# A change to a kernel

A Trainium2 kernel in raw Bass. Each change is traced through the code before it is run; then its result is given, and at the end why.

## The inputs

From the reference program:

~~~python
kernel_name = 'mk_audio_tower_d1_tok_audfeat512_r4_f71301'
~~~

The reference program's inputs, by name, type and shape:

~~~text
x: float32 [64, 750, 64]
L0_tok_weight: float32 [128, 192]
L0_tok_bias: float32 [1, 128]
L0_attn_f_in_proj: float32 [512, 128]
L0_attn_f_conv_w: float32 [256, 4]
L0_attn_f_conv_b: float32 [256]
L0_attn_f_x_proj: float32 [40, 256]
L0_attn_f_dt_w: float32 [256, 8]
L0_attn_f_dt_b: float32 [256]
L0_attn_f_A_log: float32 [256, 16]
L0_attn_f_Dv: float32 [256]
L0_attn_f_out_proj: float32 [128, 256]
L0_attn_b_in_proj: float32 [512, 128]
L0_attn_b_conv_w: float32 [256, 4]
L0_attn_b_conv_b: float32 [256]
L0_attn_b_x_proj: float32 [40, 256]
L0_attn_b_dt_w: float32 [256, 8]
L0_attn_b_dt_b: float32 [256]
L0_attn_b_A_log: float32 [256, 16]
L0_attn_b_Dv: float32 [256]
L0_attn_b_out_proj: float32 [128, 256]
L0_attn_ln_g: float32 [128]
L0_attn_ln_b: float32 [128]
L0_ffn_W: float32 [7, 160, 160]
L0_ffn_b: float32 [7, 160]
~~~

## The kernel

This version passes the check below. Parts that the changes do not touch are left out, as marked.

~~~python
from contextlib import ExitStack
import concourse.bass as bass
from concourse import mybir
F32 = mybir.dt.float32
BF16 = mybir.dt.bfloat16
ALU = mybir.AluOpType
ACT = mybir.ActivationFunctionType
SEQS, T, DM = 64, 250, 128
K2 = 96
DI, NS, RANK = 256, 16, 8
TAPS = 4
SC = 2
TC = SC * T
NCH = SEQS // SC
PHASES = 2 * NCH
TP, NT = 125, 4
PAD = TAPS - 1
TW = T + 2 * PAD
PAIRS = NS // 2
UNITS = 2 * PAIRS
TOTAL = PHASES * UNITS
RING = 5
HRING = 5
CRING = 3
WRING = 3
XR = 3 * 2 * NS + RANK
DT0 = 3 * 2 * NS
BANK = 512
UC = BANK + TC
EPS = 1e-5
EXP_SET = 6
SOFTPLUS_SET = 24
DA_AHEAD = 3
LAG = 3
CONV, GATES, XPROJ, BT, SPLIT1, Y0, SPLIT2, Y1, DT, U0, U1, UT0, UT1 = 0, 4, 5, 6, 6, 6, 7, 8, 9, 11, 12, 13, 14
TURN, TAIL0, TAIL1, TOKENS = 10, 11, 14, 15
STATS_Z, POW_Z, NORM_Z = 1, 3, 8
ADD_Z, STATS_Q, POW_Q, NORM_Q = 0, 1, 3, 5
RESIDUAL, STATS_OUT, POW_OUT, NORM_OUT, STORE = 6, 8, 9, 11, 12
W_ACT = {2: [(-2, 4), (-1, 4)], 4: [(0, 2), (1, 2), (2, 2), (3, 2)], 6: [(6, 3), (7, 3), (8, 2)], 7: [(10, 2), (11, 3), (12, 3)]}
W_POOL = {}
TURNED = sorted(list(W_ACT) + list(W_POOL))
def w_ops(table, m, k):
    found = []
    for r in sorted(table):
        for phase, at in ((m, k), (m + 1, k - UNITS)):
            done = 0
            for step, count in table[r]:
                if step == at and phase < PHASES:
                    found += [(phase, r, n) for n in range(done, done + count)]
                done += count
    return found
def w_before(table):
    found = []
    for r in sorted(table):
        done = 0
        for step, count in table[r]:
            if step < 0:
                found += [(0, r, n) for n in range(done, done + count)]
            done += count
    return found
def w_index(m, r):
    return m * len(TURNED) + TURNED.index(r)
def w_count(table, m, r):
    return m * len(table) + sorted(table).index(r) + 1
def b_products(n):
    m, k = divmod(n, UNITS)
    here = [j for j in range(k + 1) if j // 2 not in TURNED]
    return m * 2 * (PAIRS - len(TURNED)) + len(here)
def front_jobs(m):
    ends = [("y", m - 2, 0), ("y", m - 2, 1), ("dt", m, 0)] if m > 1 else [("dt", m, 0)]
    return ([("conv", m, 0), ("conv", m, 1), ("gate", m, 0), ("gate", m, 1), ("xproj", m, 0), ("bt", m, 0),
             ("split", m, 1), ends[0], ("split", m, 2), *ends[1:], ("dt", m, 1)],
            [("ut", m, 0), ("ut", m, 1)])
def all_jobs():
    early, ends = front_jobs(0)
    jobs = [("tokens", 0, 0), ("turn", 0, 0)] + early + ends + [("tokens", 1, 0)]
    for m in range(PHASES):
        i, d = divmod(m, 2)
        early, ends = front_jobs(m + 1) if m + 1 < PHASES else ([("y", m - 1, 0), ("y", m - 1, 1)], [])
        jobs += early
        jobs += [("turn", i + 1, 0)] if d == 0 and i + 1 < NCH else []
        jobs += [("tail", i - 1, 0)] if d == 0 and i > 0 else []
        jobs += ends
        jobs += [("tail", i - 1, 1)] if d == 0 and i > 0 else []
        jobs += [("tokens", i + 2, 0)] if d == 1 and i + 2 < NCH else []
    return jobs + [("y", PHASES - 1, 0), ("y", PHASES - 1, 1), ("tail", NCH - 1, 0), ("tail", NCH - 1, 1)]
JOB = {j: n for n, j in enumerate(all_jobs())}
def bank_of(*j):
    return JOB[j] % 2
def filled_at(*j):
    return JOB[j] + 1
def drained_at(*j):
    return JOB[j] // 2 + 1
def audio_tower_kernel(nc, x_t, tok_w, tok_b, dirs, ln_g, ln_b, eye, eye3, minus_eye, out):
    with ExitStack() as ctx:
        def sb(name, shape, dt=F32):
            return ctx.enter_context(nc.sbuf_tensor(name, shape, dt))
        def sem(name):
            return ctx.enter_context(nc.semaphore(name))
        tokw = sb("tokw", [K2 + 1, 2, DM])
        lng = sb("lng", [TP, DM])
        lnb = sb("lnb", [TP, DM])
        ident = sb("ident", [128, 128])
        eyes = sb("eyes", [K2, 32])
        minus32 = sb("minus32", [K2, 2, K2])
        pick = sb("pick", [K2, NS, 128], BF16)
        minus = sb("minus", [K2, 2, K2], BF16)
        inw = [sb(f"inw{d}", [128, DI]) for d in range(2)]
        convw = [sb(f"convw{d}", [128, TAPS, DI]) for d in range(2)]
        convb = sb("convb", [128, 2, 2])
        xpw = sb("xpw", [128, 2, 2, XR])
        dtw = sb("dtw", [XR, 2, DI])
        dtb = sb("dtb", [128, 2, 2])
# ... lines 115 to 131 left out
        gate = [sb(f"gate{j}", [128, 2, TC]) for j in range(3)]
        delta = [sb(f"delta{j}", [128, 2, TC]) for j in range(2)]
        u = [sb(f"u{j}", [128, 2, TC]) for j in range(2)]
        ut = [sb(f"ut{j}", [TP, NT, DI]) for j in range(2)]
        bt = [sb(f"bt{j}", [TP, NT, NS]) for j in range(2)]
        w = [sb(f"w{j}", [TP, 2, NT, DI]) for j in range(WRING)]
        parts = [sb(f"parts{j}", [K2, TC], BF16) for j in range(2)]
        c_all = sb("c_all", [128, CRING, 2, TC])
        cwb = c_all[:].rearrange("p j n t -> p (j n t)")[:, 0:2 * TAPS * DI].rearrange("p (d k e) -> p d k e", d=2, k=TAPS)
        yts = [sb(f"yts{db}", [TP, NT * 128]) for db in range(2)]
        yg = [sb(f"yg{d}", [128, 2, TC]) for d in range(2)]
        dbl = sb("dbl", [XR, TC])
        da = [sb(f"da{j}", [128, UC]) for j in range(RING)]
# ... lines 145 to 147 left out
        c_rows = [nc.dram_tensor(f"c_rows{j}", (NS, TC), F32, kind="Internal").ap() for j in range(2)]
        g_ps = [ctx.enter_context(nc.psum_tensor(f"g_ps{j}", [128, 2 * BANK], F32)) for j in range(2)]
        y_ps = [ctx.enter_context(nc.psum_tensor(f"y_ps{j}", [128, BANK], F32)) for j in range(2)]
        m_ps = [ctx.enter_context(nc.psum_tensor(f"m_ps{j}", [128, BANK], F32)) for j in range(2)]
        loaded = sem("loaded")
        setup_dve = sem("setup_dve")
# ... lines 154 to 158 left out
        job_filled = sem("job_filled")
        drained = [sem(f"drained{j}") for j in range(2)]
# ... lines 161 to 166 left out
        w_pool = sem("w_pool")
        b_filled = sem("b_filled")
# ... lines 169 to 180 left out
        block = ctx.enter_context(nc.Block())
        out_v = out.rearrange("(c j p) n -> c p j n", j=NT, p=TP)
        x_v = x_t.rearrange("h p (c t) -> c p h t", t=TC)
        xiw = [h[d][:, 0:DI] for d in range(2)]
        loads = [(tokw[0:K2], tok_w.rearrange("h p n -> p h n")), (tokw[K2:K2 + 1, 1, :], tok_b),
                 (lng[:], ln_g.partition_broadcast(TP)), (lnb[:], ln_b.partition_broadcast(TP)),
                 (ident[:], eye), (eyes[:], eye3), (minus32[:], minus_eye)]
        for d, (in_w, conv_w, conv_b, xproj_w, dt_w, dt_b, a_log, d_skip, out_w) in enumerate(dirs):
            loads += [(xiw[d], in_w[:, 0:DI]), (inw[d][:], in_w[:, DI:2 * DI]), (cwb[:, d], conv_w.partition_broadcast(128)), (convb[:, d], conv_b),
                      (xpw[:, d], xproj_w), (dtw[DT0:XR, d], dt_w), (dtb[:, d], dt_b), (a_neg[:, d], a_log),
                      (dskip[:, d], d_skip), (outw[:, d], out_w)]
        LOADED = 16 * len(loads)
        SETUP_DVE = 1 + RING + 2 + 1 + 2 + 2 * TAPS + 1 + 4
        def states(tile):
            return tile[:, 0:TC], tile[:, BANK:UC]
        def paired(tile):
            return tile[:, 0:2 * BANK].rearrange("p (n t) -> p n t", n=2)[:, :, 0:TC]
        def wait_drained(eng, *j):
            eng.wait_ge(drained[bank_of(*j)], drained_at(*j))
        @block.sync
        def _(sp):
            sp.dma_start(xin[0:K2], x_v[0]).then_inc(x_loaded, 16)
            for dst, src in loads:
                sp.dma_start(dst, src).then_inc(loaded, 16)
            def fetch(c):
                sp.wait_ge(job_filled, filled_at("tokens", c - 1, 0))
                sp.dma_start(xin[0:K2], x_v[c]).then_inc(x_loaded, 16)
            def store(c):
                sp.wait_ge(out_ready, c + 1)
                sp.dma_start(out_v[c], out_sb[:]).then_inc(out_stored, 16)
            def write_c(m):
                wait_drained(sp, "xproj", m, 0)
                if m > 1:
                    sp.wait_ge(hc_ready, UNITS * (m - 1))
                sp.dma_start(c_rows[m % 2], dbl[NS:2 * NS, :]).then_inc(c_written, 16)
            def spread_c(pair):
                m, r = divmod(pair, PAIRS)
                if r == 0:
                    sp.wait_ge(c_written, 16 * (m + 1))
                if pair >= CRING:
                    sp.wait_ge(hc_ready, 2 * (pair - CRING) + 2)
                rows = c_rows[m % 2][2 * r:2 * r + 2, :]
                sp.dma_start(c_all[:, pair % CRING], rows.partition_broadcast(128)).then_inc(c_ready[pair % CRING], 16)
# ... lines 224 to 244 left out
        def _(pe):
            pe.wait_ge(loaded, LOADED)
            def bank(*j):
                if JOB[j] >= 2:
                    pe.wait_ge(drained[bank_of(*j)], drained_at(*j) - 1)
                return m_ps[bank_of(*j)]
            def turned(dst, src, rows, first=True, last=True):
                return pe.matmul(dst, src, ident[0:rows, 0:rows], start=first, stop=last, is_transpose=True,
                                 skip_group_check=True)
            def tokens(c):
                pe.wait_ge(x_loaded, 16 * (c + 1))
                m = bank("tokens", c, 0)
                for j in range(NT):
                    for half_k in range(2):
                        rows = K2 + half_k
                        mm = pe.matmul(m[0:TP, j * DM:(j + 1) * DM], xin[0:rows, half_k, j * TP:(j + 1) * TP],
                                       tokw[0:rows, half_k, :], start=half_k == 0, stop=half_k == 1)
                mm.then_inc(job_filled, 1)
            def turn(c):
                pe.wait_ge(z_ready, c + 1)
                m = bank("turn", c, 0)
                for j in range(NT):
                    mm = pe.transpose(m[:, j * TP:(j + 1) * TP], z[c % 3][:, j, :], ident[0:TP, 0:TP])
                mm.then_inc(job_filled, 1)
            def columns(m):
                return m[:, 0:TC].rearrange("p (s t) -> p s t", s=SC)
            def conv(p, db, part):
                d = p % 2
                if part == 0:
                    wait_drained(pe, "turn", p // 2, 0)
                m = bank("conv", p, db)
                for k in range(2 * part, 2 * part + 2):
                    moving = zt[:, :, k:k + T] if d == 0 else zt[:, :, TW - 1 - k:TW - 1 - k - T:-1]
                    mm = pe.matmul(columns(m), convw[d][:, k, db * 128:(db + 1) * 128], moving,
                                   start=k == 0, stop=k == TAPS - 1)
                if part == 1:
                    mm.then_inc(job_filled, 1)
            def gates(p, db):
                d = p % 2
                m = bank("gate", p, db)
                moving = zt[:, :, PAD:PAD + T] if d == 0 else zt[:, :, PAD + T - 1:PAD - 1:-1]
                pe.matmul(columns(m), inw[d][:, db * 128:(db + 1) * 128], moving,
                          start=True, stop=True).then_inc(job_filled, 1)
            def xproj(p):
                m = bank("xproj", p, 0)
                for db in range(2):
                    wait_drained(pe, "conv", p, db)
                    mm = pe.matmul(m[0:XR, 0:TC], xpw[:, p % 2, db, :], xc[p % 3][:, db, :],
                                   start=db == 0, stop=db == 1)
                mm.then_inc(job_filled, 1)
            def split(p, n):
                m = bank("split", p, n)
                pe.matmul(m[0:K2, 0:TC], minus[:, n - 1, :], parts[p % 2][:], start=False, stop=True,
                          skip_group_check=True).then_inc(job_filled, 1)
            def dt_proj(p, db):
                wait_drained(pe, "xproj", p, 0)
                m = bank("dt", p, db)
                pe.matmul(m[:, 0:TC], dtw[DT0:XR, p % 2, db * 128:(db + 1) * 128], dbl[DT0:XR, :],
                          start=True, stop=True).then_inc(job_filled, 1)
            def turn_b(p):
                wait_drained(pe, "xproj", p, 0)
                m = bank("bt", p, 0)
                for j in range(NT):
                    mm = turned(m[0:TP, j * NS:(j + 1) * NS], dbl[0:NS, j * TP:(j + 1) * TP], NS)
                mm.then_inc(job_filled, 1)
            def turn_u(p, db):
                pe.wait_ge(u_ready, 2 * p + db + 1)
                m = bank("ut", p, db)
                for j in range(NT):
                    mm = turned(m[0:TP, j * 128:(j + 1) * 128], u[p % 2][:, db, j * TP:(j + 1) * TP], 128)
                mm.then_inc(job_filled, 1)
            def y_back(p, db):
                m = bank("y", p, db)
                pe.matmul(m[:, 0:TC], skipw[:, p % 2, db, :], xc[p % 3][:, db, :], start=True, stop=False,
                          skip_group_check=True)
                pe.wait_ge(yt_ready, 2 * p + db + 1)
                for j in range(NT):
                    mm = turned(m[:, j * TP:(j + 1) * TP], yts[db][:, j * 128:(j + 1) * 128], TP, first=False,
                                last=j == NT - 1)
                mm.then_inc(job_filled, 1)
            def out_proj(c, part):
                for n in range(4):
                    wait_drained(pe, "y", 2 * c + n // 2, n % 2)
                m = bank("tail", c, part)
                for j in range(2):
                    at = (2 * part + j) * TP
                    for n in range(4):
                        mm = pe.matmul(m[0:TP, j * DM:(j + 1) * DM], yg[n // 2][:, n % 2, at:at + TP],
                                       outw[:, n // 2, n % 2, :], start=n == 0, stop=n == 3)
                mm.then_inc(job_filled, 1)
            def fill_g(n):
                p, k = divmod(n, UNITS)
# ... lines 337 to 339 left out
                g = g_ps[n % 2]
                if r in TURNED:
                    if r in W_ACT:
                        pe.wait_ge(w_act, w_count(W_ACT, p, r))
                    else:
                        pe.wait_ge(w_pool, w_count(W_POOL, p, r))
                    src = w[w_index(p, r) % WRING]
                    for e in range(2):
                        for j in range(NT):
                            at = e * BANK + j * TP
                            mm = turned(g[:, at:at + TP], src[:, e, j, db * 128:(db + 1) * 128], TP)
                    mm.then_inc(b_filled, 1)
                else:
                    if k <= 1:
                        wait_drained(pe, "split", p, 2)
                    pe.matmul(g[:, 0:TC], pick[:, 2 * r, :], parts[p % 2][:], start=True, stop=True)
                    pe.matmul(g[:, BANK:UC], pick[:, 2 * r + 1, :], parts[p % 2][:],
                              start=True, stop=True).then_inc(b_filled, 1)
            def add_up(n):
                p, k = divmod(n, UNITS)
                r, db = divmod(k, 2)
                if r == 0 and p > 0:
                    pe.wait_ge(yt_ready, 2 * (p - 1) + db + 1)
                pe.wait_ge(hc_ready, n + 1)
                for e in range(2):
                    for j in range(NT):
                        mm = turned(y_ps[db][0:TP, j * 128:(j + 1) * 128], states(h[n % HRING])[e][:, j * TP:(j + 1) * TP], 128,
                                    first=r == 0 and e == 0 and j == 0, last=r == PAIRS - 1 and e == 1)
                mm.then_inc(summed, 1)
            pe.wait_ge(setup_dve, SETUP_DVE)
            tokens(0)
            turn(0)
            for db in range(2):
                conv(0, db, 0)
                conv(0, db, 1)
            gates(0, 0)
            gates(0, 1)
            xproj(0)
            turn_b(0)
            split(0, 1)
            dt_proj(0, 0)
            split(0, 2)
            dt_proj(0, 1)
            turn_u(0, 0)
            turn_u(0, 1)
            tokens(1)
            fill_g(0)
            for m in range(PHASES):
                i, d = divmod(m, 2)
                front, more = m + 1 < PHASES, d == 0 and i + 1 < NCH
                for k in range(UNITS):
# ... lines 391 to 393 left out
                    if front:
                        if CONV <= k < CONV + 4:
                            conv(m + 1, (k - CONV) // 2, (k - CONV) % 2)
                        if k == GATES:
                            gates(m + 1, 0)
                            gates(m + 1, 1)
                        if k == XPROJ:
                            xproj(m + 1)
                        if k == BT:
                            turn_b(m + 1)
                        if k == SPLIT1:
                            split(m + 1, 1)
                    if m > 0 and k == Y0:
                        y_back(m - 1, 0)
                    if m == 0 and k == Y0:
                        dt_proj(1, 0)
                    if front and k == SPLIT2:
                        split(m + 1, 2)
                    if m > 0 and k == Y1:
                        y_back(m - 1, 1)
                    if front and k == DT:
                        if m > 0:
                            dt_proj(m + 1, 0)
                        dt_proj(m + 1, 1)
                    if more and k == TURN:
                        turn(i + 1)
                    if d == 0 and i > 0 and k == TAIL0:
                        out_proj(i - 1, 0)
                    if front:
                        if k == UT0:
                            turn_u(m + 1, 0)
                        if k == UT1:
                            turn_u(m + 1, 1)
                    if d == 0 and i > 0 and k == TAIL1:
                        out_proj(i - 1, 1)
                    if d == 1 and i + 2 < NCH and k == TOKENS:
                        tokens(i + 2)
                    if n >= LAG:
                        add_up(n - LAG)
            for n in range(TOTAL - LAG, TOTAL):
# ... lines 434 to 439 left out
        def _(act):
            act.wait_ge(loaded, LOADED)
            act.activation(a_neg[:], a_neg[:], ACT.Exp).then_inc(setup_act, 1)
            def bank(*j):
                act.wait_ge(job_filled, filled_at(*j))
                return m_ps[bank_of(*j)]
            def tokens(c):
                if c >= 3:
                    act.wait_ge(h1_ready, c - 2)
                m = bank("tokens", c, 0)
                act.activation(h0[c % 3][:].rearrange("p j n -> p (j n)"), m[0:TP, :],
                               ACT.Copy).then_inc(drained[bank_of("tokens", c, 0)], 1)
            def norm_z(c):
                act.wait_ge(ln_ready[0], c + 1)
                if c >= 3:
                    act.wait_ge(s_ready, c - 2)
                for j in range(NT):
                    op = act.activation(z[c % 3][:, j, :], h0[c % 3][:, j, :], ACT.Identity,
                                        bias=shift[:, 0, j:j + 1],
                                        scale=rstd[:, 0, j:j + 1])
                op.then_inc(z_ready, 1)
            def zt_copy(c):
                m = bank("turn", c, 0)
                act.activation(zt[:, :, PAD:PAD + T], m[:, 0:TC].rearrange("p (s t) -> p s t", s=SC),
                               ACT.Copy).then_inc(drained[bank_of("turn", c, 0)], 1)
            def silus(p):
                d = p % 2
                if p >= 3:
                    act.wait_ge(job_filled, filled_at("y", p - 3, 1))
                    act.wait_ge(u_ready, 2 * (p - 3) + 2)
                for db in range(2):
                    m = bank("conv", p, db)
                    act.activation(xc[p % 3][:, db, :], m[:, 0:TC], ACT.Silu,
                                   bias=convb[:, d, db:db + 1]).then_inc(drained[bank_of("conv", p, db)], 1)
            def gates(p, db):
                if p >= 3:
                    wait_drained(act, "y", p - 3, db)
                m = bank("gate", p, db)
                act.activation(gate[p % 3][:, db, :], m[:, 0:TC],
                               ACT.Silu).then_inc(drained[bank_of("gate", p, db)], 1)
            def xproj(p):
                if p > 0:
                    act.wait_ge(job_filled, filled_at("bt", p - 1, 0))
                    act.wait_ge(c_written, 16 * p)
                if p > 1:
                    act.wait_ge(b_filled, UNITS * (p - 1))
                m = bank("xproj", p, 0)
                act.activation(dbl[:], m[0:XR, 0:TC], ACT.Copy)
                act.activation(parts[p % 2][:], m[0:K2, 0:TC],
                               ACT.Copy).then_inc(drained[bank_of("xproj", p, 0)], 1)
            def split(p, n):
                m = bank("split", p, n)
                act.activation(parts[p % 2][:], m[0:K2, 0:TC], ACT.Copy).then_inc(drained[bank_of("split", p, n)], 1)
            def softplus(p, db):
                if p > 1:
                    act.wait_ge(u_ready, 2 * (p - 2) + db + 1)
                m = bank("dt", p, db)
                act.activation(delta[p % 2][:, db, :], m[:, 0:TC], ACT.Softplus,
                               bias=dtb[:, p % 2, db:db + 1]).then_inc(drained[bank_of("dt", p, db)], 1)
            def bt_copy(p):
                if p > 1 and W_POOL:
                    act.wait_ge(w_pool, len(W_POOL) * (p - 1))
                m = bank("bt", p, 0)
                act.activation(bt[p % 2][:].rearrange("p j n -> p (j n)"), m[0:TP, 0:NT * NS],
                               ACT.Copy).then_inc(drained[bank_of("bt", p, 0)], 1)
            def ut_copy(p, db):
                m = bank("ut", p, db)
                act.activation(ut[p % 2][:, :, db * 128:(db + 1) * 128],
                               m[0:TP, :].rearrange("p (j e) -> p j e", j=NT),
                               ACT.Copy).then_inc(drained[bank_of("ut", p, db)], 1)
            def make_w(p, r, n):
                e, j = divmod(n, NT)
                if n == 0:
                    wait_drained(act, "bt", p, 0)
                    wait_drained(act, "ut", p, 1)
                    if w_index(p, r) >= WRING:
                        q, v = divmod(w_index(p, r) - WRING, len(TURNED))
                        act.wait_ge(b_filled, UNITS * q + 2 * TURNED[v] + 2)
                op = act.activation(w[w_index(p, r) % WRING][:, e, j, :], ut[p % 2][:, j, :], ACT.Copy,
                                    scale=bt[p % 2][:, j, 2 * r + e:2 * r + e + 1])
                if n == 2 * NT - 1:
                    op.then_inc(w_act, 1)
            def yt_copy(p, db):
                act.wait_ge(summed, UNITS * p + UNITS - 1 + db)
                if p > 0:
                    act.wait_ge(job_filled, filled_at("y", p - 1, db))
                act.activation(yts[db][:], y_ps[db][0:TP, :], ACT.Copy).then_inc(yt_ready, 1)
            def out_half(c, part):
                if c > 0:
                    act.wait_ge(out_ready, c)
                m = bank("tail", c, part)
                act.activation(s[:, 2 * part:2 * part + 2, :].rearrange("p j n -> p (j n)"), m[0:TP, 0:2 * DM],
                               ACT.Copy, scale=0.5).then_inc(drained[bank_of("tail", c, part)], 1)
            def norm_q(c):
                act.wait_ge(ln_ready[1], c + 1)
                for j in range(NT):
                    op = act.activation(s[:, j, :], s[:, j, :], ACT.Identity, bias=shift[:, 1, j:j + 1],
                                        scale=rstd[:, 1, j:j + 1])
                op.then_inc(q_ready, 1)
            def norm_out(c):
                if c > 0:
                    act.wait_ge(out_stored, 16 * c)
                act.wait_ge(ln_ready[2], c + 1)
                for j in range(NT):
                    op = act.activation(out_sb[:, j, :], s[:, j, :], ACT.Identity, bias=shift[:, 2, j:j + 1],
                                        scale=gain[:, j:j + 1])
                op.then_inc(out_ready, 1)
            def load_set(which):
                act.add_instruction(mybir.InstLoadActFuncSet(name=nc.get_next_instruction_name(),
                                                             act_func_set_id=which, ins=[], outs=[]))
            def decay(n):
                p, k = divmod(n, UNITS)
                r, db = divmod(k, 2)
                if r == 0:
                    wait_drained(act, "dt", p, db)
                if n >= RING:
                    act.wait_ge(scanned, n - (RING - 1))
                steps = delta[p % 2][:, db, :].rearrange("p (s t) -> p s t", s=SC)[:, :, 1:T]
                for j in range(2):
                    op = act.activation(states(da[n % RING])[j].rearrange("p (s t) -> p s t", s=SC)[:, :, 1:T], steps, ACT.Exp,
                                        scale=a_neg[:, p % 2, db, 2 * r + j:2 * r + j + 1])
                op.then_inc(da_ready, 1)
            act.wait_ge(setup_dve, SETUP_DVE)
            tokens(0)
            norm_z(0)
            zt_copy(0)
            silus(0)
            gates(0, 0)
            gates(0, 1)
            xproj(0)
            bt_copy(0)
            split(0, 1)
            load_set(SOFTPLUS_SET)
            softplus(0, 0)
            split(0, 2)
            softplus(0, 1)
            load_set(EXP_SET)
            for n in range(DA_AHEAD):
                decay(n)
            ut_copy(0, 0)
            ut_copy(0, 1)
            tokens(1)
            for op in w_before(W_ACT):
                make_w(*op)
            for m in range(PHASES):
                i, d = divmod(m, 2)
                front, more = m + 1 < PHASES, d == 0 and i + 1 < NCH
                for k in range(UNITS):
# ... lines 588 to 592 left out
                    if front:
                        if k == GATES:
                            silus(m + 1)
                            gates(m + 1, 0)
                            gates(m + 1, 1)
                            load_set(EXP_SET)
                        if k == XPROJ:
                            xproj(m + 1)
                        if k == BT:
                            bt_copy(m + 1)
                        if k == SPLIT1:
                            split(m + 1, 1)
                        if k == SPLIT2:
                            split(m + 1, 2)
                        if k == DT:
                            load_set(SOFTPLUS_SET)
                            softplus(m + 1, 0)
                            softplus(m + 1, 1)
                            load_set(EXP_SET)
                    if more and k == NORM_Z:
                        norm_z(i + 1)
                    if more and k == TURN:
                        zt_copy(i + 1)
                    if d == 0 and i > 0 and k == TAIL0:
                        out_half(i - 1, 0)
                    if front:
                        if k == UT0:
                            ut_copy(m + 1, 0)
                        if k == UT1:
                            ut_copy(m + 1, 1)
                    if d == 0 and i > 0 and k == TAIL1:
                        out_half(i - 1, 1)
                    for op in w_ops(W_ACT, m, k):
                        make_w(*op)
                    if d == 1 and i + 2 < NCH and k == TOKENS:
                        tokens(i + 2)
                    if d == 1 and i > 0:
# ... lines 630 to 640 left out
        def _(pool):
            pool.memset(half[:], -0.5).then_inc(setup_pool, 1)
            pool.wait_ge(loaded, LOADED)
            def spread(row):
                return row[:].unsqueeze(1).broadcast_to([TP, NT, DM])
            def power(n, c):
                pool.wait_ge(ln_step[n], 2 * c + 2)
                pool.tensor_scalar(minus_mean[:, n, :], meanvar[:, n, :, 0], -1.0, None, ALU.mult)
                pool.tensor_scalar(vareps[:, n, :], meanvar[:, n, :, 1], EPS, None, ALU.add).then_inc(ln_pow[n], 1)
                pool.wait_ge(ln_pow[n], 2 * c + 1)
                pool.tensor_tensor(rstd[:, n, :], vareps[:, n, :], half[:], ALU.pow).then_inc(ln_pow[n], 1)
                pool.wait_ge(ln_pow[n], 2 * c + 2)
                if n == 2:
                    pool.tensor_scalar(gain[:], rstd[:, n, :], 1.0, None, ALU.add)
                pool.tensor_tensor(shift[:, n, :], minus_mean[:, n, :], rstd[:, n, :],
                                   ALU.mult).then_inc(ln_ready[n], 1)
            def make_u(p, db):
                wait_drained(pool, "dt", p, db)
                if p > 1:
                    pool.wait_ge(dbx_ready, b_products(UNITS * (p - 1) - 1))
                    pool.wait_ge(job_filled, filled_at("ut", p - 2, db))
                pool.tensor_tensor(u[p % 2][:, db, :], delta[p % 2][:, db, :], xc[p % 3][:, db, :],
                                   ALU.mult).then_inc(u_ready, 1)
            def make_w(p, r, n):
                e, j = divmod(n, NT)
                if n == 0:
                    wait_drained(pool, "bt", p, 0)
                    wait_drained(pool, "ut", p, 0)
                    wait_drained(pool, "ut", p, 1)
                    if w_index(p, r) >= WRING:
                        q, v = divmod(w_index(p, r) - WRING, len(TURNED))
                        pool.wait_ge(b_filled, UNITS * q + 2 * TURNED[v] + 2)
                op = pool.tensor_scalar(w[w_index(p, r) % WRING][:, e, j, :], ut[p % 2][:, j, :],
                                        bt[p % 2][:, j, 2 * r + e:2 * r + e + 1], None, ALU.mult)
                if n == 2 * NT - 1:
                    op.then_inc(w_pool, 1)
            def times_c(n):
                pair = n // 2
                pool.wait_ge(c_ready[pair % CRING], 16 * (pair // CRING + 1))
                pool.wait_ge(scanned, n + 1)
                hc = paired(h[n % HRING])
                pool.tensor_tensor(hc, hc, c_all[:, pair % CRING], ALU.mult).then_inc(hc_ready, 1)
            def add_z(c):
                wait_drained(pool, "tail", c, 0)
                wait_drained(pool, "tail", c, 1)
                pool.tensor_tensor(s[:], s[:], z[c % 3][:], ALU.add).then_inc(s_ready, 1)
            def residual(c):
                pool.wait_ge(q_ready, c + 1)
                pool.tensor_tensor(s[:], s[:], spread(lng), ALU.mult).then_inc(h1_step, 1)
                pool.wait_ge(h1_step, 2 * c + 1)
                pool.tensor_tensor(s[:], s[:], spread(lnb), ALU.add).then_inc(h1_step, 1)
                pool.wait_ge(h1_step, 2 * c + 2)
                pool.tensor_tensor(s[:], s[:], h0[c % 3][:], ALU.add).then_inc(h1_ready, 1)
# ... lines 694 to 729 left out
        def _(dve):
            dve.memset(zt[:], 0.0).then_inc(setup_dve, 1)
            for j in range(RING):
                dve.memset(da[j][:], 0.0).then_inc(setup_dve, 1)
            for j in range(2):
                dve.memset(g_ps[j][:, TC:BANK], 0.0).then_inc(setup_dve, 1)
            dve.memset(xin[K2:K2 + 1, :, :], 1.0).then_inc(setup_dve, 1)
            dve.wait_ge(loaded, LOADED)
            dve.tensor_copy(pick[:], eyes[:, 0:NS].unsqueeze(2).broadcast_to([K2, NS, 128])).then_inc(setup_dve, 1)
            dve.tensor_copy(minus[:], minus32[:]).then_inc(setup_dve, 1)
            for d in range(2):
                for k in range(TAPS):
                    dve.tensor_tensor(convw[d][:, k, :], xiw[d], cwb[:, d, k, :],
                                      ALU.mult).then_inc(setup_dve, 1)
                for db in range(2):
                    dve.tensor_scalar(skipw[:, d, db, :], ident[:], dskip[:, d, db:db + 1], None,
                                      ALU.mult).then_inc(setup_dve, 1)
            dve.wait_ge(setup_act, 1)
            dve.tensor_scalar(a_neg[:], a_neg[:], -1.0, None, ALU.mult).then_inc(setup_dve, 1)
            def statistics(n, src, c):
                for j in range(NT):
                    op = dve.bn_stats(stats[:, n, j, :], src[:, j, :])
                op.then_inc(ln_step[n], 1)
                dve.wait_ge(ln_step[n], 2 * c + 1)
                for j in range(NT):
                    op = dve.bn_aggr(meanvar[:, n, j, :], stats[:, n, j, :])
                op.then_inc(ln_step[n], 1)
            def times_b(n):
                p, k = divmod(n, UNITS)
                r, db = divmod(k, 2)
                dve.wait_ge(u_ready, 2 * p + db + 1)
                dve.wait_ge(b_filled, n + 1)
                g = paired(g_ps[n % 2])
                dve.tensor_tensor(g, u[p % 2][:, db, :].unsqueeze(1).broadcast_to([128, 2, TC]), g,
                                  ALU.mult).then_inc(dbx_ready, 1)
            def scan(n):
                p, k = divmod(n, UNITS)
                dve.wait_ge(da_ready, n + 1)
                if n >= HRING:
                    dve.wait_ge(summed, n - (HRING - 1))
                if k // 2 in TURNED:
                    dve.wait_ge(b_filled, n + 1)
                else:
                    dve.wait_ge(dbx_ready, b_products(n))
                dve.tensor_tensor_scan(h[n % HRING][:, 0:UC], da[n % RING][:], g_ps[n % 2][:, 0:UC], 0.0,
                                       ALU.mult, ALU.add).then_inc(scanned, 1)
            def gated(p, db):
                d = p % 2
                wait_drained(dve, "gate", p, db)
                dve.wait_ge(job_filled, filled_at("y", p, db))
                if p > 1:
                    dve.wait_ge(job_filled, filled_at("tail", p // 2 - 1, 1))
                dst = yg[d][:, db, :].rearrange("p (s t) -> p s t", s=SC)
                dst = dst if d == 0 else dst[:, :, ::-1]
                y = m_ps[bank_of("y", p, db)][:, 0:TC]
                dve.tensor_tensor(dst, gate[p % 3][:, db, :].rearrange("p (s t) -> p s t", s=SC),
                                  y.rearrange("p (s t) -> p s t", s=SC),
                                  ALU.mult).then_inc(drained[bank_of("y", p, db)], 1)
            wait_drained(dve, "tokens", 0, 0)
            statistics(0, h0[0], 0)
            for m in range(PHASES):
                i, d = divmod(m, 2)
                more = d == 0 and i + 1 < NCH
                for k in range(UNITS):
                    n = UNITS * m + k
                    if m > 0 and k in (Y0 + 1, Y1 + 1):
                        gated(m - 1, 0 if k == Y0 + 1 else 1)
                    if (k // 2) not in TURNED:
                        times_b(n)
                    scan(n)
                    if more and k == STATS_Z:
                        wait_drained(dve, "tokens", i + 1, 0)
                        dve.wait_ge(z_ready, i + 1)
# ... lines 803 to 819 left out
def kernel(x, L0_tok_weight, L0_tok_bias, L0_attn_ln_g, L0_attn_ln_b, L0_ffn_W, L0_ffn_b, **attn):
# ... lines 821 to 825 left out
    def given(name, a):
        arrays[name] = np.ascontiguousarray(a)
        return nc.dram_tensor(name, arrays[name].shape, mybir.dt.from_np(arrays[name].dtype), kind="ExternalInput").ap()
    def halves(a):
        return np.moveaxis(np.asarray(a).reshape(2, 128, *np.asarray(a).shape[1:]), 0, 1)
# ... lines 831 to 838 left out
        rows = np.concatenate([bc_rows, bc_rows, bc_rows, dt_rows])
# ... lines 840 to 845 left out
    eye = given("eye", np.eye(128, dtype=np.float32))
    eye3 = given("eye3", np.tile(np.eye(32, dtype=np.float32), (3, 1)))
    minus = np.zeros((K2, 2, K2), np.float32)
# ... lines 849 to 851 left out
    minus_eye = given("minus_eye", minus)
    out = nc.dram_tensor("out", (SEQS * T, DM), F32, kind="ExternalOutput").ap()
# ... lines 854 to 857 left out
~~~

## The check

Each version is built for the chip and then run in the instruction-level simulator with its race detector on. The run must end, and the outputs must be finite and agree with the reference within bounds. A version can fail by a data race, a semaphore race, a deadlock, NaN or inf, wrong values, a read of memory that it has not written, or a refusal by the build. The simulator fills memory that was never written with NaN and refuses most reads of bytes that still belong to an earlier tile.

## Change 1, to the kernel above

~~~diff
--- before.py
+++ after.py
@@ -2,7 +2,6 @@
 import concourse.bass as bass
 from concourse import mybir
 F32 = mybir.dt.float32
-BF16 = mybir.dt.bfloat16
 ALU = mybir.AluOpType
 ACT = mybir.ActivationFunctionType
 SEQS, T, DM = 64, 250, 128
@@ -32,13 +31,13 @@
 SOFTPLUS_SET = 24
 DA_AHEAD = 3
 LAG = 3
-CONV, GATES, XPROJ, BT, SPLIT1, Y0, SPLIT2, Y1, DT, U0, U1, UT0, UT1 = 0, 4, 5, 6, 6, 6, 7, 8, 9, 11, 12, 13, 14
-TURN, TAIL0, TAIL1, TOKENS = 10, 11, 14, 15
+CONV, GATES, XPROJ, DT, SOFTPLUS, BT, Y0, Y1, U0, U1, UT0, UT1 = 0, 4, 5, 7, 8, 8, 9, 10, 10, 11, 12, 13
+TURN, TAIL0, TAIL1, TOKENS = 13, 13, 14, 15
 STATS_Z, POW_Z, NORM_Z = 1, 3, 8
 ADD_Z, STATS_Q, POW_Q, NORM_Q = 0, 1, 3, 5
 RESIDUAL, STATS_OUT, POW_OUT, NORM_OUT, STORE = 6, 8, 9, 11, 12
-W_ACT = {2: [(-2, 4), (-1, 4)], 4: [(0, 2), (1, 2), (2, 2), (3, 2)], 6: [(6, 3), (7, 3), (8, 2)], 7: [(10, 2), (11, 3), (12, 3)]}
-W_POOL = {}
+W_ACT = {2: [(-2, 4), (-1, 4)], 5: [(0, 2), (1, 2), (2, 2), (3, 2)], 6: [(5, 3), (6, 3), (7, 2)], 7: [(9, 2), (10, 2), (11, 2), (12, 2)]}
+W_POOL = {3: [(0, 1), (2, 1)]}
 TURNED = sorted(list(W_ACT) + list(W_POOL))
 def w_ops(table, m, k):
     found = []
@@ -68,21 +67,18 @@
     here = [j for j in range(k + 1) if j // 2 not in TURNED]
     return m * 2 * (PAIRS - len(TURNED)) + len(here)
 def front_jobs(m):
-    ends = [("y", m - 2, 0), ("y", m - 2, 1), ("dt", m, 0)] if m > 1 else [("dt", m, 0)]
-    return ([("conv", m, 0), ("conv", m, 1), ("gate", m, 0), ("gate", m, 1), ("xproj", m, 0), ("bt", m, 0),
-             ("split", m, 1), ends[0], ("split", m, 2), *ends[1:], ("dt", m, 1)],
-            [("ut", m, 0), ("ut", m, 1)])
+    ends = [("y", m - 2, 0), ("y", m - 2, 1)] if m > 1 else []
+    return ([("conv", m, 0), ("conv", m, 1), ("gate", m, 0), ("gate", m, 1), ("xproj", m, 0),
+             ("dt", m, 0), ("dt", m, 1), ("bt", m, 0)] + ends, [("ut", m, 0), ("ut", m, 1)])
 def all_jobs():
     early, ends = front_jobs(0)
     jobs = [("tokens", 0, 0), ("turn", 0, 0)] + early + ends + [("tokens", 1, 0)]
     for m in range(PHASES):
         i, d = divmod(m, 2)
         early, ends = front_jobs(m + 1) if m + 1 < PHASES else ([("y", m - 1, 0), ("y", m - 1, 1)], [])
-        jobs += early
+        jobs += early + ends
         jobs += [("turn", i + 1, 0)] if d == 0 and i + 1 < NCH else []
-        jobs += [("tail", i - 1, 0)] if d == 0 and i > 0 else []
-        jobs += ends
-        jobs += [("tail", i - 1, 1)] if d == 0 and i > 0 else []
+        jobs += [("tail", i - 1, 0), ("tail", i - 1, 1)] if d == 0 and i > 0 else []
         jobs += [("tokens", i + 2, 0)] if d == 1 and i + 2 < NCH else []
     return jobs + [("y", PHASES - 1, 0), ("y", PHASES - 1, 1), ("tail", NCH - 1, 0), ("tail", NCH - 1, 1)]
 JOB = {j: n for n, j in enumerate(all_jobs())}
@@ -102,10 +98,6 @@
         lng = sb("lng", [TP, DM])
         lnb = sb("lnb", [TP, DM])
         ident = sb("ident", [128, 128])
-        eyes = sb("eyes", [K2, 32])
-        minus32 = sb("minus32", [K2, 2, K2])
-        pick = sb("pick", [K2, NS, 128], BF16)
-        minus = sb("minus", [K2, 2, K2], BF16)
         inw = [sb(f"inw{d}", [128, DI]) for d in range(2)]
         convw = [sb(f"convw{d}", [128, TAPS, DI]) for d in range(2)]
         convb = sb("convb", [128, 2, 2])
@@ -135,7 +127,6 @@
         ut = [sb(f"ut{j}", [TP, NT, DI]) for j in range(2)]
         bt = [sb(f"bt{j}", [TP, NT, NS]) for j in range(2)]
         w = [sb(f"w{j}", [TP, 2, NT, DI]) for j in range(WRING)]
-        parts = [sb(f"parts{j}", [K2, TC], BF16) for j in range(2)]
         c_all = sb("c_all", [128, CRING, 2, TC])
         cwb = c_all[:].rearrange("p j n t -> p (j n t)")[:, 0:2 * TAPS * DI].rearrange("p (d k e) -> p d k e", d=2, k=TAPS)
         yts = [sb(f"yts{db}", [TP, NT * 128]) for db in range(2)]
@@ -184,13 +175,13 @@
         xiw = [h[d][:, 0:DI] for d in range(2)]
         loads = [(tokw[0:K2], tok_w.rearrange("h p n -> p h n")), (tokw[K2:K2 + 1, 1, :], tok_b),
                  (lng[:], ln_g.partition_broadcast(TP)), (lnb[:], ln_b.partition_broadcast(TP)),
-                 (ident[:], eye), (eyes[:], eye3), (minus32[:], minus_eye)]
+                 (ident[:], eye)]
         for d, (in_w, conv_w, conv_b, xproj_w, dt_w, dt_b, a_log, d_skip, out_w) in enumerate(dirs):
             loads += [(xiw[d], in_w[:, 0:DI]), (inw[d][:], in_w[:, DI:2 * DI]), (cwb[:, d], conv_w.partition_broadcast(128)), (convb[:, d], conv_b),
                       (xpw[:, d], xproj_w), (dtw[DT0:XR, d], dt_w), (dtb[:, d], dt_b), (a_neg[:, d], a_log),
                       (dskip[:, d], d_skip), (outw[:, d], out_w)]
         LOADED = 16 * len(loads)
-        SETUP_DVE = 1 + RING + 2 + 1 + 2 + 2 * TAPS + 1 + 4
+        SETUP_DVE = 1 + RING + 2 + 1 + 2 * TAPS + 1 + 4
         def states(tile):
             return tile[:, 0:TC], tile[:, BANK:UC]
         def paired(tile):
@@ -292,10 +283,6 @@
                     mm = pe.matmul(m[0:XR, 0:TC], xpw[:, p % 2, db, :], xc[p % 3][:, db, :],
                                    start=db == 0, stop=db == 1)
                 mm.then_inc(job_filled, 1)
-            def split(p, n):
-                m = bank("split", p, n)
-                pe.matmul(m[0:K2, 0:TC], minus[:, n - 1, :], parts[p % 2][:], start=False, stop=True,
-                          skip_group_check=True).then_inc(job_filled, 1)
             def dt_proj(p, db):
                 wait_drained(pe, "xproj", p, 0)
                 m = bank("dt", p, db)
@@ -343,18 +330,17 @@
                         pe.wait_ge(w_act, w_count(W_ACT, p, r))
                     else:
                         pe.wait_ge(w_pool, w_count(W_POOL, p, r))
-                    src = w[w_index(p, r) % WRING]
-                    for e in range(2):
-                        for j in range(NT):
-                            at = e * BANK + j * TP
-                            mm = turned(g[:, at:at + TP], src[:, e, j, db * 128:(db + 1) * 128], TP)
-                    mm.then_inc(b_filled, 1)
-                else:
-                    if k <= 1:
-                        wait_drained(pe, "split", p, 2)
-                    pe.matmul(g[:, 0:TC], pick[:, 2 * r, :], parts[p % 2][:], start=True, stop=True)
-                    pe.matmul(g[:, BANK:UC], pick[:, 2 * r + 1, :], parts[p % 2][:],
-                              start=True, stop=True).then_inc(b_filled, 1)
+                elif k <= 1:
+                    wait_drained(pe, "bt", p, 0)
+                for e in range(2):
+                    for j in range(NT):
+                        if r in TURNED:
+                            rows = w[w_index(p, r) % WRING][:, e, j, db * 128:(db + 1) * 128]
+                        else:
+                            rows = bt[p % 2][:, j, 2 * r + e:2 * r + e + 1].broadcast_to([TP, 128])
+                        at = e * BANK + j * TP
+                        mm = turned(g[:, at:at + TP], rows, TP)
+                mm.then_inc(b_filled, 1)
             def add_up(n):
                 p, k = divmod(n, UNITS)
                 r, db = divmod(k, 2)
@@ -375,11 +361,9 @@
             gates(0, 0)
             gates(0, 1)
             xproj(0)
+            dt_proj(0, 0)
+            dt_proj(0, 1)
             turn_b(0)
-            split(0, 1)
-            dt_proj(0, 0)
-            split(0, 2)
-            dt_proj(0, 1)
             turn_u(0, 0)
             turn_u(0, 1)
             tokens(1)
@@ -399,31 +383,24 @@
                             gates(m + 1, 1)
                         if k == XPROJ:
                             xproj(m + 1)
+                        if k == DT:
+                            dt_proj(m + 1, 0)
+                            dt_proj(m + 1, 1)
                         if k == BT:
                             turn_b(m + 1)
-                        if k == SPLIT1:
-                            split(m + 1, 1)
                     if m > 0 and k == Y0:
                         y_back(m - 1, 0)
-                    if m == 0 and k == Y0:
-                        dt_proj(1, 0)
-                    if front and k == SPLIT2:
-                        split(m + 1, 2)
                     if m > 0 and k == Y1:
                         y_back(m - 1, 1)
-                    if front and k == DT:
-                        if m > 0:
-                            dt_proj(m + 1, 0)
-                        dt_proj(m + 1, 1)
-                    if more and k == TURN:
-                        turn(i + 1)
-                    if d == 0 and i > 0 and k == TAIL0:
-                        out_proj(i - 1, 0)
                     if front:
                         if k == UT0:
                             turn_u(m + 1, 0)
                         if k == UT1:
                             turn_u(m + 1, 1)
+                    if more and k == TURN:
+                        turn(i + 1)
+                    if d == 0 and i > 0 and k == TAIL0:
+                        out_proj(i - 1, 0)
                     if d == 0 and i > 0 and k == TAIL1:
                         out_proj(i - 1, 1)
                     if d == 1 and i + 2 < NCH and k == TOKENS:
@@ -481,15 +458,8 @@
                 if p > 0:
                     act.wait_ge(job_filled, filled_at("bt", p - 1, 0))
                     act.wait_ge(c_written, 16 * p)
-                if p > 1:
-                    act.wait_ge(b_filled, UNITS * (p - 1))
                 m = bank("xproj", p, 0)
-                act.activation(dbl[:], m[0:XR, 0:TC], ACT.Copy)
-                act.activation(parts[p % 2][:], m[0:K2, 0:TC],
-                               ACT.Copy).then_inc(drained[bank_of("xproj", p, 0)], 1)
-            def split(p, n):
-                m = bank("split", p, n)
-                act.activation(parts[p % 2][:], m[0:K2, 0:TC], ACT.Copy).then_inc(drained[bank_of("split", p, n)], 1)
+                act.activation(dbl[:], m[0:XR, 0:TC], ACT.Copy).then_inc(drained[bank_of("xproj", p, 0)], 1)
             def softplus(p, db):
                 if p > 1:
                     act.wait_ge(u_ready, 2 * (p - 2) + db + 1)
@@ -497,8 +467,10 @@
                 act.activation(delta[p % 2][:, db, :], m[:, 0:TC], ACT.Softplus,
                                bias=dtb[:, p % 2, db:db + 1]).then_inc(drained[bank_of("dt", p, db)], 1)
             def bt_copy(p):
-                if p > 1 and W_POOL:
-                    act.wait_ge(w_pool, len(W_POOL) * (p - 1))
+                if p > 1:
+                    act.wait_ge(b_filled, UNITS * (p - 1))
+                    if W_POOL:
+                        act.wait_ge(w_pool, len(W_POOL) * (p - 1))
                 m = bank("bt", p, 0)
                 act.activation(bt[p % 2][:].rearrange("p j n -> p (j n)"), m[0:TP, 0:NT * NS],
                                ACT.Copy).then_inc(drained[bank_of("bt", p, 0)], 1)
@@ -567,15 +539,13 @@
             gates(0, 0)
             gates(0, 1)
             xproj(0)
-            bt_copy(0)
-            split(0, 1)
             load_set(SOFTPLUS_SET)
             softplus(0, 0)
-            split(0, 2)
             softplus(0, 1)
             load_set(EXP_SET)
             for n in range(DA_AHEAD):
                 decay(n)
+            bt_copy(0)
             ut_copy(0, 0)
             ut_copy(0, 1)
             tokens(1)
@@ -598,28 +568,24 @@
                             load_set(EXP_SET)
                         if k == XPROJ:
                             xproj(m + 1)
-                        if k == BT:
-                            bt_copy(m + 1)
-                        if k == SPLIT1:
-                            split(m + 1, 1)
-                        if k == SPLIT2:
-                            split(m + 1, 2)
-                        if k == DT:
+                        if k == SOFTPLUS:
                             load_set(SOFTPLUS_SET)
                             softplus(m + 1, 0)
                             softplus(m + 1, 1)
                             load_set(EXP_SET)
+                        if k == BT:
+                            bt_copy(m + 1)
                     if more and k == NORM_Z:
                         norm_z(i + 1)
-                    if more and k == TURN:
-                        zt_copy(i + 1)
-                    if d == 0 and i > 0 and k == TAIL0:
-                        out_half(i - 1, 0)
                     if front:
                         if k == UT0:
                             ut_copy(m + 1, 0)
                         if k == UT1:
                             ut_copy(m + 1, 1)
+                    if more and k == TURN:
+                        zt_copy(i + 1)
+                    if d == 0 and i > 0 and k == TAIL0:
+                        out_half(i - 1, 0)
                     if d == 0 and i > 0 and k == TAIL1:
                         out_half(i - 1, 1)
                     for op in w_ops(W_ACT, m, k):
@@ -662,7 +628,6 @@
                 pool.tensor_tensor(u[p % 2][:, db, :], delta[p % 2][:, db, :], xc[p % 3][:, db, :],
                                    ALU.mult).then_inc(u_ready, 1)
             def make_w(p, r, n):
-                e, j = divmod(n, NT)
                 if n == 0:
                     wait_drained(pool, "bt", p, 0)
                     wait_drained(pool, "ut", p, 0)
@@ -670,9 +635,9 @@
                     if w_index(p, r) >= WRING:
                         q, v = divmod(w_index(p, r) - WRING, len(TURNED))
                         pool.wait_ge(b_filled, UNITS * q + 2 * TURNED[v] + 2)
-                op = pool.tensor_scalar(w[w_index(p, r) % WRING][:, e, j, :], ut[p % 2][:, j, :],
-                                        bt[p % 2][:, j, 2 * r + e:2 * r + e + 1], None, ALU.mult)
-                if n == 2 * NT - 1:
+                b_cols = bt[p % 2][:, :, 2 * r + n:2 * r + n + 1].broadcast_to([TP, NT, DI])
+                op = pool.tensor_tensor(w[w_index(p, r) % WRING][:, n], ut[p % 2][:], b_cols, ALU.mult)
+                if n == 1:
                     op.then_inc(w_pool, 1)
             def times_c(n):
                 pair = n // 2
@@ -735,8 +700,6 @@
                 dve.memset(g_ps[j][:, TC:BANK], 0.0).then_inc(setup_dve, 1)
             dve.memset(xin[K2:K2 + 1, :, :], 1.0).then_inc(setup_dve, 1)
             dve.wait_ge(loaded, LOADED)
-            dve.tensor_copy(pick[:], eyes[:, 0:NS].unsqueeze(2).broadcast_to([K2, NS, 128])).then_inc(setup_dve, 1)
-            dve.tensor_copy(minus[:], minus32[:]).then_inc(setup_dve, 1)
             for d in range(2):
                 for k in range(TAPS):
                     dve.tensor_tensor(convw[d][:, k, :], xiw[d], cwb[:, d, k, :],
@@ -792,8 +755,8 @@
                 more = d == 0 and i + 1 < NCH
                 for k in range(UNITS):
                     n = UNITS * m + k
-                    if m > 0 and k in (Y0 + 1, Y1 + 1):
-                        gated(m - 1, 0 if k == Y0 + 1 else 1)
+                    if m > 0 and k in (Y0 + 2, Y1 + 2):
+                        gated(m - 1, 0 if k == Y0 + 2 else 1)
                     if (k // 2) not in TURNED:
                         times_b(n)
                     scan(n)
~~~

### Trace

1. The hunks in the diff's order:
 - The import drops `BF16`.
 - The stage constants move: DT 7, SOFTPLUS 8, BT 8, Y0 9, Y1 10, U0/U1 10/11, UT0/UT1 12/13, TURN 13, TAIL0 13. `W_ACT` becomes {2,5,6,7} and `W_POOL` {3}.
 - `front_jobs` and `all_jobs` are reordered, which touches every m_ps bank parity, `job_filled` and `drained`.
 - SBUF tiles `eyes`, `minus32`, `pick`, `minus` and `parts` go, with their loads, and `SETUP_DVE` loses 2.
 - PE: `split` goes. `fill_g` transposes a broadcast `bt` column for unturned pairs. The prologue and loop are reordered.
 - ACT: `xproj` writes only `dbl` and loses a `b_filled` wait. `bt_copy` gains it. The prologue and loop are reordered.
 - Pool: `make_w` becomes two `tensor_tensor` operations.
 - DVE: two setup copies go, and `gated` moves to Y0+2 and Y1+2.

2. Setup counts. `SETUP_DVE` = 1+5+2+1+8+1+4 = 22. The increments are zt 1, da 5, g_ps 2, xin 1, convw 8, skipw 4 and a_neg 1, which is 22. `LOADED` is computed from `len(loads)`. The names list has 12 entries and 12 values. SBUF only shrinks.

3. Job order against PE order. For middle m the table gives conv0, conv1, gate0, gate1, xproj, dt0, dt1, bt, y0, y1, ut0, ut1, then turn and tail0, tail1 (even m) or tokens (odd m). PE issues conv at k=0..3, gates at 4, xproj at 5, dt at 7, bt at 8, y at 9 and 10, ut0 at 12, ut1 at 13, then turn and tail0 in the same k=13 below it, tail1 at 14 and tokens at 15. At m=0 there are no y jobs in either. In the last phase both have only y(m-1). The prologue is tokens, turn, conv, gates, xproj, dt, dt, bt, ut, ut, tokens in both. The orders agree.

4. Drain order. ACT drains silus and gates at 4, xproj at 5, softplus twice and then bt at 8, ut at 12 and 13, turn and tail0 at 13, tail1 at 14, tokens at 15. The ACT prologue also has dt, dt, bt. DVE drains y. Can DVE and ACT increments of one `drained` swap? Job n+2 is filled only after `drained_at(*j) - 1`, so its drain cannot precede job n's. The counts stay exact.

5. Does moving `gated` to k=11 and 12 block PE? ut0 needs y0 drained. PE at k=12 waits for it, while DVE at 11 needs y0 filled (PE k=9) and, from the previous trip, scan(10). Scan(10) needs b_filled 11 and summed 6. If fill_g runs one unit ahead (its call is in a left-out part, but `fill_g(0)` precedes the loop), b_filled 11 comes at PE k=9, and add_up(5) at k=8. ut1 at k=13 needs y1, drained at DVE 12, which needs PE k=10 and scan(11). tail0 at 13 needs the same drain. No cycle appears.

6. Do PE waits at 8, 9 and 10 close on ACT? bt needs dt0 drained, y0 needs dt1, y1 needs bt, and all three drains are in ACT k=8. If ACT takes decay(n+3) first there, decay(11) asks scanned 7, met by scans 0 to 6. `softplus` asks only for u_ready of p-2. These waits point to earlier work.

7. `dbl` reuse. `xproj(p)` waits `filled_at("bt", p - 1, 0)` and `c_written` 16p. Readers of the old `dbl` are dt0, dt1, bt and the C DMA. dt now precedes bt in job order, and the Trainium skill states that matmuls complete in program order, so bt's increment covers both dt matmuls. The removed `b_filled` wait guarded `parts`, which is gone.

8. `bt` reuse. PE now reads `bt[p % 2]` for r = 0, 1, 4. `bt_copy(p)` waits `b_filled` ≥ 16(p-1), that is every fill through phase p-2, and w_pool ≥ p-1, which covers Pool's readings through p-2. ACT's own make_w readings of p-2 are covered by the same `b_filled` wait, since PE's fills of phase p-2 waited on `w_act`. For p=2 the values are 16 and 1. The first read of phase p waits at `elif k <= 1: wait_drained(pe, "bt", p, 0)`, and later pairs follow on PE. `ut_copy` follows `bt_copy` on ACT, so the w_pool wait covers `ut` too.

9. The ring w, with TURNED [2,3,5,6,7], index 5m+v and 3 slots:
 - r=2 of phase m+1 (ACT k=14) waits for the user of 5m+2, r=5: 16m+12. Fill 11 is issued by then.
 - r=3 (Pool k=0) waits for 5(m-1)+3, r=6: 16(m-1)+14.
 - r=5 (ACT k=0) waits 16m, the last fill of the phase before.
 - r=6 (ACT k=5) waits 16m+6, the fill before k=5.
 - r=7 (ACT k=9) waits for r=3: 16m+8.

 Use comes later: r=5 complete at 3, first read by fill 10; r=6 at 7, fill 12; r=7 at 12, fill 14 (PE about k=13). ACT at 12 needs ut0 from PE k=12, which precedes it. Operation counts are 8 per ACT entry and 2 for Pool, matching `n == 2 * NT - 1` and `n == 1`. `w_count` gives 4p+1..4p+4 in completion order 2,5,6,7; for Pool it is p+1. At p=0 only indices 3 and 4 wait, on q=0. The ring holds.

10. Does Pool call its schedule at all? `W_POOL` was empty before, and the Pool loop (694 to 729) is left out. If `w_ops(W_POOL, ...)` is not called there, PE would hang at fill 6. The printed `make_w`, `w_pool` semaphore and the table's own format point to that loop, but the call is not visible.

11. Pool operands. `w[..][:, n]` is [125,4,256], `ut[p % 2][:]` is [125,4,256], and `b_cols` is a [125,4,1] slice broadcast to the same shape. All are fp32 in SBUF, legal for Pool. Each partition reads itself, so no cross-core dependency arises. Inputs wait for bt, ut0 and ut1 drains. The unsignalled half n=0 precedes the n=1 operation on the same queue; the skill states GpSimd is FIFO per Q7 core, and each core owns the same partitions in both.

12. New PE operand: the stationary `bt` column, [125,1] broadcast to [125,128] with step 0. Step 0 lies in the weight-load range that the Trainium skill gives. The output is [128,125] fp32 at e*512 + j*125, at most column 500 of each bank. Columns 500 to 511 keep the zeros of the memset, which scan reads. Row i, column t becomes B[t], the same for every channel: exactly the factor `times_b` wants. Every transpose overwrites, so flags do no harm.

13. `b_products`: three unturned pairs, 6 per phase; `times_b` runs for k = 0,1,2,3,8,9. At n=15 it yields 6 and at n=16 it yields 7, matching the DVE increments. `scan` and `make_u` use it consistently.

14. Remaining reuse. `zt_copy(i+1)` waits for turn at PE k=13, after conv and gates of phase 2i+1 on PE. `gated(p)` waits for tail(p//2-1,1), issued in phase p or before. u is made at Pool 10 and 11, before ut at 12 and 13. decay of phase m+1 starts about k=13, after softplus at 8 and `load_set(EXP_SET)`.

15. `minus_eye` and `eye3` remain arguments without use; part of `kernel` is left out and nothing printed refuses an unread input. No printed line reads a removed tile.

16. Weighing: no certain fault is found. The riskiest new access is the PE read of `bt[p % 2]` against its rewrite, closed by `act.wait_ge(b_filled, UNITS * (p - 1))` in `bt_copy`. Residual risk lies in the unseen Pool call and in timing of unseen stages. The forecast is that the version passes.

Verdict before the run: it passes the check (chance of passing: 88 in 100).

### Result

The version passed the check. It also gave the right result on a Trainium2 chip.

## Why change 1 passed

A near version deadlocked:

~~~text
DeadlockException: Deadlock detected!
simulate(): machine quiescent with 26 timeline(s) still parked — deadlock:
  core 0 I-107: parked on SemWait { wait: SyncWait { sync_type: semaphore, id: 129, ant_name: Some("hc_ready"), wait_mode: sem_ge_imm, wait_value: Some(16), wait_reg: None }, receive_overhead_ns: 0 }
  core 0 I-1829: parked on SemWait { wait: SyncWait { sync_type: semaphore, id: 123, ant_name: Some("w_act"), wait_mode: sem_ge_imm, wait_value: Some(4), wait_reg: None }, receive_overhead_ns: 29 }
[cut]
~~~

From that version to this one:

~~~diff
--- before.py
+++ after.py
@@ -33,5 +33,5 @@
 LAG = 3
 CONV, GATES, XPROJ, DT, SOFTPLUS, BT, Y0, Y1, U0, U1, UT0, UT1 = 0, 4, 5, 7, 8, 8, 9, 10, 10, 11, 12, 13
-TURN, TAIL0, TAIL1, TOKENS = 12, 13, 14, 15
+TURN, TAIL0, TAIL1, TOKENS = 13, 13, 14, 15
 STATS_Z, POW_Z, NORM_Z = 1, 3, 8
 ADD_Z, STATS_Q, POW_Q, NORM_Q = 0, 1, 3, 5
~~~

The easiest break was PE's issue order against the job table. `job_filled` is one running count, and `all_jobs()` places ut0, ut1, turn. `TURN, TAIL0, TAIL1, TOKENS = 13, 13, 14, 15` with UT1 = 13 makes both engines take ut1 and then turn, in stage 13.

The near version had TURN = 12 and UT1 = 13. At m=0, PE issues turn in stage 12 before ut1. ACT's `zt_copy(1)`, also in stage 12, waits `filled_at("turn", 1, 0)`, a count that includes ut1. ACT therefore stops before that stage's `(12, 2)` entry of `W_ACT`, the last two operations of r=7. PE needs them: `w_count(W_ACT, 0, 7)` is 4, the value in `w_act` ... `wait_value: Some(4)`. That wait belongs to fill 14. The fill call is left out, but the message puts it likely ahead of `turn_u(1, 1)`. ACT waits for ut1, and PE waits for r=7 before it can issue ut1. The `hc_ready` wait for 16 is likely a consequence.

The rule comes from the code, and the message fits it: a wait on a shared count needs PE to issue in table order. With TURN = 13, ACT finishes r=7 in stage 12, before `zt_copy`.

The trace in hindsight. The forecast was right. Step 3 decided it: it put ut1 before turn inside k=13. Step 9 added that r=7 is complete at 12 for fill 14.

Step 6, "asks only for u_ready of p-2": false, since `softplus` also waits `job_filled` through `bank("dt", p, db)`, filled at PE stage 7. Step 12, "Every transpose overwrites": false, since `y_back` and `add_up` accumulate transposes with `first=False`. In `fill_g` the default `first=True` is what overwrites. The step range that step 12 cites belongs to Fast Weight Load, which the Trainium skill gives only for non-fp32 weights, so it says nothing about the fp32 `bt` operand.

Step 5 (fill one unit ahead), step 10 (the Pool call) and step 14 (u at Pool 10 and 11) rested on left-out lines. The pass settles that Pool feeds `w_pool` and that the step-0 `bt` operand works, on the chip too.

To carry over. When stage constants or job order change around one shared running count, compare issue order with the table inside each stage. Then check which later work on the waiting engine, such as the last `make_w` operations, the issuing engine needs first.
